# A change to a kernel

A Trainium2 kernel in raw Bass. Each change is traced through the code before it is run; then its result is given, and at the end why.

## The inputs

From the reference program:

~~~python
kernel_name = 'mk_xattn_ffn_d1_seqx_r8_02c0a2'
~~~

The reference program's inputs, by name, type and shape:

~~~text
x: float32 [4, 256, 128]
ctx_512: float32 [4, 64, 64]
L0_xattn_Wk: float32 [128, 128]
L0_xattn_bk: float32 [128]
L0_xattn_Wq: float32 [128, 128]
L0_xattn_bq: float32 [128]
L0_xattn_Wv: float32 [128, 128]
L0_xattn_bv: float32 [128]
L0_xattn_Wck: float32 [64, 128]
L0_xattn_bck: float32 [128]
L0_xattn_Wcq: float32 [128, 128]
L0_xattn_bcq: float32 [128]
L0_xattn_Wcv: float32 [64, 128]
L0_xattn_bcv: float32 [128]
L0_xattn_Wp: float32 [128, 128]
L0_xattn_bp: float32 [128]
L0_ffn_Wr: float32 [128, 32]
L0_ffn_br: float32 [32]
L0_ffn_Wg_s: float32 [128, 64]
L0_ffn_bg_s: float32 [64]
L0_ffn_Wu_s: float32 [128, 64]
L0_ffn_bu_s: float32 [64]
L0_ffn_Wd_s: float32 [64, 128]
L0_ffn_bd_s: float32 [128]
L0_ffn_Wg: float32 [32, 128, 64]
L0_ffn_bg: float32 [32, 64]
L0_ffn_Wu: float32 [32, 128, 64]
L0_ffn_bu: float32 [32, 64]
L0_ffn_Wd: float32 [32, 64, 128]
L0_ffn_bd: float32 [32, 128]
~~~

## The kernel

This version passes the check below. Parts that the changes do not touch are left out, as marked.

~~~python
from contextlib import ExitStack
import concourse.bass as bass
from concourse import mybir
F32 = mybir.dt.float32
F32R = mybir.dt.float32r
BF16 = mybir.dt.bfloat16
ACT = mybir.ActivationFunctionType
ALU = mybir.AluOpType
AX = mybir.AxisListType
P = 128
BATCH, SEQ, C = 4, 256, 128
CTX, CTX_C = 64, 64
HEADS, D = 16, 8
# ... lines 14 to 16 left out
TOKENS = BATCH * SEQ
CTX_KEYS = BATCH * CTX
TILES = TOKENS // P
CHUNK = 512
CHUNKS = TOKENS // CHUNK
PARTS = 3
QUERY_PARTS, KEY_PARTS = (0, 1, 0), (0, 0, 1)
# ... lines 24 to 31 left out
PAIRS = EXPERTS // 2
UNITS = PAIRS + 1
SHARED = PAIRS
# ... lines 35 to 41 left out
LEAD = 6
LAST = 4
WORK = ([(u, c) for c in range(CHUNKS) for u in range(LEAD)]
# ... lines 45 to 48 left out
SLOTS = 6
# ... lines 50 to 55 left out
B_NAT0, B_NATC, B_NAT1, B_ST, B_OUT, B_MISC = 0, 1, 2, 4, 6, 7
B_GATE, B_UP, B_WIDE = 0, 2, 4
B_QKC, B_VALUE, B_BIAS, B_CK = 4, 7, 2, 3
B_CV = B_OUT
FIRST_BATCHES = 2
def build(nc, x, ctx, w, out):
    with ExitStack() as stack:
        def sb(name, shape, dt=F32, until=None):
            return (until or stack).enter_context(nc.sbuf_tensor(name, shape, dt))
        def sem(name):
            return stack.enter_context(nc.semaphore(name))
        psum = stack.enter_context(nc.psum_tensor("psum", [P, 8, CHUNK], F32))
# ... lines 68 to 78 left out
        w_qkv_hi = sb("w_qkv_hi", [P, 5, C], F32R)
# ... lines 80 to 93 left out
        w_ffn_hi = sb("w_ffn_hi", [P, SLOTS, 3, P], F32R)
        w_ffn_lo = sb("w_ffn_lo", [P, SLOTS, 3, P], F32R)
# ... lines 96 to 101 left out
        xT_hi = sb("xT_hi", [P, TOKENS], F32R)
        xT_lo = sb("xT_lo", [P, TOKENS], F32R)
# ... lines 104 to 155 left out
        in_ffn = [sem(f"in_ffn{k}") for k in range(SLOTS)]
# ... lines 157 to 162 left out
        rows_set = sem("rows_set")
# ... lines 164 to 176 left out
        ffn_lo = sem("ffn_lo")
# ... lines 178 to 187 left out
        xT_split = sem("xT_split")
        qkc_split = sem("qkc_split")
        have_value = sem("have_value")
# ... lines 191 to 199 left out
        yT_split = sem("yT_split")
        x1_ready = sem("x1_ready")
        var2_ready = sem("var2_ready")
        x2_normed = sem("x2_normed")
        x2T_split = sem("x2T_split")
        w_r_split = sem("w_r_split")
        b_down_split = sem("b_down_split")
        logits_ready = sem("logits_ready")
        route_ready = sem("route_ready")
        gated_done = sem("gated_done")
        hid_done = sem("hid_done")
# ... lines 211 to 218 left out
        qkc_rounded = sem("qkc_rounded")
# ... lines 220 to 223 left out
        shift_placed = sem("shift_placed")
# ... lines 225 to 229 left out
        routeT_ready = sem("routeT_ready")
        gate_done = sem("gate_done")
# ... lines 232 to 240 left out
        m_qkc = sem("m_qkc")
        m_v = sem("m_v")
# ... lines 243 to 252 left out
        m_gate = sem("m_gate")
# ... lines 254 to 261 left out
        def bank(n, cols=CHUNK):
            return psum[:, n, 0:cols]
        def tokens(b, tile=None):
# ... lines 265 to 273 stand in the diff
                tail_at.setdefault(4 * b + 6 + n, []).append((name, b))
            between_at[4 * b + 8] = [("norm", b)]
            late_at[4 * b + 11] = [("route_turn", b)]
        beside = {(0, "A"): ("attend", STEPS - 1),
                  (0, "B"): ("turn_out", STEPS - 2),
                  (1, "A"): ("x2_turn", BATCH - 2),
                  (1, "B"): ("router", BATCH - 2),
                  (1, "C"): ("turn_out", STEPS - 1),
                  (2, "A"): ("y_turn", BATCH - 1),
                  (2, "B"): ("project", BATCH - 1),
                  (3, "A"): ("route_turn", BATCH - 2),
                  (4, "A"): ("x2_turn", BATCH - 1),
                  (4, "B"): ("router", BATCH - 1),
                  (6, "A"): ("route_turn", BATCH - 1)}
        v_beside = {(0, "B"): ("norm", BATCH - 2),
                    (1, "C"): ("router", BATCH - 2),
                    (2, "A"): ("weights", BATCH - 2),
                    (2, "C"): ("project", BATCH - 1),
                    (3, "B"): ("norm", BATCH - 1),
                    (4, "C"): ("router", BATCH - 1),
# ... lines 294 to 307 stand in the diff
            return hid_lo_done, VECTOR_LO.index(n) + 1
        def routed(n):
            return sum(u != SHARED for u, _ in WORK[:n])
        def rows_of(n):
            return slice(INNER if WORK[n][0] == SHARED else 0, P)
        HALF = CHUNK // 2
        HALVES = (slice(0, HALF), slice(HALF, CHUNK))
        block = stack.enter_context(nc.Block())
        def rows_of_part(part):
            return slice(part, SHIFT_ROW, PARTS)
# ... lines 318 to 321 left out
        def place_keys(eng, b, g, parts=range(PARTS)):
            mine = slice(PART * g, PART * (g + 1))
            for part in parts:
                half = KEY_PARTS[part]
                eng.dma_start(key_rows[rows_of_part(part), b % 2, g, :].bitcast(F32),
                              keys[mine, half, tokens(b)].bitcast(F32)).then_inc(keys_of(b, g)[0], 16)
        def place_queries(eng, b, g, parts=range(PARTS)):
            mine = slice(PART * g, PART * (g + 1))
            for part in parts:
                half = QUERY_PARTS[part]
                eng.dma_start(query_rows[rows_of_part(part), b % 2, g, :, :].bitcast(F32),
                              queries[mine, half, b, :, :].bitcast(F32)).then_inc(placed_q[b % 2][g], 16)
        def place_ctx_keys(eng, g):
            for part, half in enumerate(KEY_PARTS):
                eng.dma_start(ckey_rows[rows_of_part(part), g, :].bitcast(F32),
                              ckeys[PART * g:PART * (g + 1), half, :].bitcast(F32)).then_inc(placed_ck[g], 16)
# ... lines 338 to 341 left out
        def ckey_block(g, j):
            return (ckey_blocks[0:ROWS, g, :, j, :],
                    ckey_rows[0:ROWS, g, :].rearrange("p (b k) -> p b k", b=BATCH).bitcast(F32),
                    head_mask[0:ROWS, j:j + 1])
        def place_batch(sp, b):
            sp.wait_ge(qkc_rounded, 3 * b + 1)
            sp.wait_ge(qkc_split, 3 * b + 1)
            for g in range(GROUPS):
# ... lines 350 to 355 left out
                if g == 0:
                    sp.wait_ge(qkc_rounded, 3 * b + 3)
                    sp.wait_ge(qkc_split, 3 * b + 3)
                place_queries(sp, b, g)
        def load_unit(sp, u):
            slot = u % SLOTS
            if u >= SLOTS:
                sp.wait_ge(ffn_lo, u - SLOTS + 1)
# ... lines 364 to 374 left out
        def _(sp):
# ... lines 376 to 396 left out
            sp.wait_ge(rows_set, 1)
            sp.wait_ge(qkc_rounded, 1)
            place_keys(sp, 0, 0, (0, 1))
            sp.wait_ge(qkc_split, 1)
            place_keys(sp, 0, 0, (2,))
            sp.wait_ge(qkc_split, 3)
# ... lines 403 to 425 left out
        def _(pool):
# ... lines 427 to 435 left out
            pool.memset(key_rows[:, :, :, :].bitcast(F32), -1.0).then_inc(rows_set, 1)
# ... lines 437 to 456 left out
            pool.wait_ge(qkc_rounded, 1)
            pool.wait_ge(qkc_split, 1)
# ... lines 459 to 496 left out
            def split_unit(u):
                k = u % SLOTS
                pool.wait_ge(ffn_rounded, u + 1)
                ins = pool.tensor_tensor(w_ffn_lo[:, k, :, :], w_ffn[:, k, :, :], w_ffn_hi[:, k, :, :].bitcast(F32),
                                         ALU.subtract).then_inc(ffn_lo, 1)
# ... lines 502 to 510 left out
            def tail(name, b):
                if name == "project":
                    pool.wait_ge(var2_ready, b + 1)
                    pool.tensor_tensor(rstd[:, 2 * b:2 * b + 2], var_eps[:, 2 * b:2 * b + 2], minus_half[:, 0:2],
                                       ALU.pow).then_inc(have_rstd, 1)
            for i in range(STEPS):
# ... lines 517 to 526 left out
                for name, b in tail_at.get(i, ()):
                    tail(name, b)
# ... lines 529 to 539 left out
                if i < BATCH:
# ... lines 541 to 543 left out
                if ROUND_STEP <= i < ROUND_STEP + SLOTS:
# ... lines 545 to 547 left out
            def lower_half(n):
                pool.wait_ge(hid_rounded, n + 1)
                if n >= 3:
# ... lines 551 to 562 stand in the diff
            act.dma_start(w_ctx[:, 0, :], w["Wck"]).then_inc(in_w_ck, 16)
            for name, r0 in (("bq", BIAS_Q), ("bcq", BIAS_CQ)):
                act.dma_start(qkc_bias[r0 - BIAS_Q:r0 - BIAS_Q + 1, :], row(w[name])).then_inc(in_q_bias, 16)
            def expand(i):
                b, g = divmod(i, GROUPS)
                if i == 0:
                    act.wait_ge(have_mask, 1)
                act.wait_ge(*keys_of(b, g))
                if i >= RING:
                    act.wait_ge(m_st, 4 * (i - RING) + 4)
                for j in (2, 3):
                    blocks, rows, mine = key_block(i, j)
                    act.activation(blocks, rows, ACT.Identity, scale=mine).then_inc(a_blocks_set, 1)
# ... lines 576 to 583 left out
            act.copy(ctxT[:, :, 1, :], psum[0:CTX_C, B_VALUE, 0:CTX_KEYS]
                     .rearrange("p (b k) -> p b k", b=BATCH)).then_inc(have_ctxT2, 1)
            act.wait_ge(in_w_kq, 32)
            for n in (1, 0):
                ins = act.copy(w_qkv_hi[:, n, :], w_qkv[:, n, :])
            ins.then_inc(w_qkv_rounded, 1)
            def round_x(b):
                act.wait_ge(t_x, b + 1)
# ... lines 592 to 598 stand in the diff
            for b in range(FIRST_BATCHES):
                if b == 0:
                    act.wait_ge(in_w_cqv, 32)
                    act.copy(w_qkv_hi[:, 2:4, :], w_qkv[:, 2:4, :]).then_inc(w_qkv_rounded, 1)
                    act.wait_ge(have_bias_cols, 1)
                    act.wait_ge(m_ck, 1)
                    act.activation(ckeys[:, 0, :], bank(B_CK, CTX_KEYS), ACT.Identity,
# ... lines 606 to 621 stand in the diff
                act.copy(query_rows[SHIFT_ROW:ROWS, b % 2, g, :, :],
                         psum[0:GROUP, B_MISC, :].rearrange("p (s n) -> p s n", s=2)).then_inc(shift_placed, 1)
            def exps(i, parts):
                if i >= 2:
                    act.wait_ge(m_out, i - 1)
                for c in parts:
                    act.wait_ge(m_st, 4 * i + c + 1)
                    act.activation(probs[:, i % 2, c, :], bank(B_ST + c % 2), ACT.Exp,
                                   scale=SCALE).then_inc(exp_done, 1)
            def copy_out(i):
# ... lines 632 to 634 left out
                act.copy(o_sb[:, i % 2, :], bank(B_OUT)).then_inc(o_copied, 1)
            def round_unit(u):
                k = u % SLOTS
                act.wait_ge(in_ffn[k], 48 * (u // SLOTS + 1))
                if u >= SLOTS:
                    act.wait_ge(m_down, LAST_USE[u - SLOTS] + 1)
                act.copy(w_ffn_hi[:, k, :, :], w_ffn[:, k, :, :]).then_inc(ffn_rounded, 1)
            def tail(name, b):
# ... lines 643 to 650 stand in the diff
                if name == "x2_turn":
                    act.wait_ge(t_x2, b + 1)
                    copy_hi(xT_hi[:, tokens(b)], bank(B_MISC, SEQ), x2T_rounded)
                if name == "route_turn":
                    act.wait_ge(t_route, b + 1)
                    act.copy(routeT[:, tokens(b)], bank(B_MISC, SEQ)).then_inc(routeT_ready, 1)
            def tail_rest(name, b):
                if name == "router":
                    act.wait_ge(logits_ready, b + 1)
                    act.activation(exp_neg[:, :, :], logits[:, :, :], ACT.Exp, scale=-1.0).then_inc(exp_neg_ready, 1)
# ... lines 661 to 667 stand in the diff
            for t in range(*NORM_GROUPS[2]):
                norm(t)
            expand(2)
            for i in range(STEPS):
# ... lines 672 to 675 left out
                if i + 3 < STEPS:
                    expand(i + 3)
                if i == 6:
                    act.wait_ge(in_w_p, 16)
                    act.copy(w_qkv_hi[:, 4, :], w_qkv[:, 4, :]).then_inc(w_qkv_rounded, 1)
# ... lines 681 to 684 left out
                if ROUND_STEP <= i < ROUND_STEP + SLOTS:
# ... lines 686 to 692 left out
                for name, b in tail_at.get(i, ()):
                    tail(name, b)
                if i:
                    copy_out(i - 1)
                for name, b in tail_at.get(i, ()):
                    tail_rest(name, b)
                for name, b in late_at.get(i, ()):
                    tail(name, b)
            def left_over(n, slot):
# ... lines 702 to 704 left out
                tail(name, b)
                name, b = v_beside.get((n, slot), ("", 0))
                if name == "router":
                    tail_rest(name, b)
            act.wait_ge(have_ffn_bias, 1)
            for k in range(2):
                for g in range(GROUPS):
                    act.wait_ge(*keys_of(BATCH - 2 + k, g))
# ... lines 713 to 717 left out
            for n in range(ITEMS + 1):
                if n < ITEMS:
                    u, _ = WORK[n]
                    act.wait_ge(m_gate, n + 1)
                    if n >= 3:
                        if WORK[n - 3][0] == SHARED:
                            act.wait_ge(hid_done, n - 2)
# ... lines 725 to 727 left out
                    for part in (slice(0, CHUNK),) if n < LAST_ITEM else HALVES:
                        act.activation(gate[rows_of(n), n % 3, part], psum[of, B_GATE + n % 2, part], ACT.Silu,
                                       bias=bias_cols[of, BIAS_GATE + u:BIAS_GATE + u + 1]).then_inc(gate_done, 1)
                left_over(n, "A")
                if 1 <= n <= LAST_ITEM:
                    act.wait_ge(hid_done, n)
# ... lines 734 to 741 left out
                if n == CHUNK_DONE[0] + 3:
                    act.wait_ge(m_down, CHUNK_DONE[0] + 1)
                    act.copy(ffnT[:, :], bank(6)).then_inc(ffnT_copied, 1)
            for h, part in enumerate(HALVES):
                act.wait_ge(last_hid, h + 1)
                if h == 0:
                    act.wait_ge(m_down, LAST_ITEM - 2)
                act.copy(hid_hi[INNER:P, LAST_ITEM % 3, part],
                         hid[INNER:P, LAST_ITEM % 3, part]).then_inc(last_hi, 1)
            act.wait_ge(m_down, ITEMS)
            act.wait_ge(t_ffn, 1)
            for part in HALVES:
                act.copy(ffnT[:, part], bank(7)[:, part]).then_inc(ffnT_copied, 1)
        @block.vector
        def _(dve):
# ... lines 757 to 771 left out
            def stats_of(k):
                dve.wait_ge(in_x[k], 16)
                norm_stats(x_sb, slice(*NORM_GROUPS[k]), var_ready)
# ... lines 775 to 779 left out
            def expand(i):
                b, g = divmod(i, GROUPS)
                dve.wait_ge(*keys_of(b, g))
                if i >= RING:
                    dve.wait_ge(m_st, 4 * (i - RING) + 4)
                for j in (0, 1):
                    blocks, rows, mine = key_block(i, j)
                    dve.tensor_scalar(blocks, rows, mine, None, ALU.mult).then_inc(v_blocks_set, 1)
# ... lines 788 to 792 left out
            def lo_weights(n):
                return dve.tensor_tensor(w_qkv_lo[:, n, :], w_qkv[:, n, :], w_qkv_hi[:, n, :].bitcast(F32),
# ... lines 795 to 803 left out
            dve.tensor_copy(ctxT[:, :, 0, :],
                            psum[0:CTX_C, B_VALUE, 0:CTX_KEYS].rearrange("p (b k) -> p b k", b=BATCH)
# ... lines 806 to 810 left out
                dve.tensor_tensor(dst, src, which, ALU.add).then_inc(done, 1)
            def split_x(b):
                dve.wait_ge(xT_rounded, b + 1)
                lo_half(xT_lo[:, tokens(b)], bank(b % 2, SEQ), xT_hi[:, tokens(b)], xT_split)
            def split_qkc(b, n):
                bias = ORDER[n][1]
                dve.wait_ge(qkc_rounded, 3 * b + n + 1)
                dve.scalar_tensor_tensor(out=projected(b, n, 1), in0=product_bank(b, n),
                                         scalar=bias_cols[:, bias:bias + 1],
                                         in1=projected(b, n, 0).bitcast(F32),
                                         op0=ALU.add, op1=ALU.subtract).then_inc(qkc_split, 1)
            def values(b):
                dve.wait_ge(m_v, b + 1)
                if b == 0:
# ... lines 825 to 831 stand in the diff
            stats_of(1)
            dve.wait_ge(t_bias, 1)
            dve.tensor_copy(bias_cols[:, BIAS_Q:BIAS_ROWS],
                            bank(B_BIAS, 4)).then_inc(have_bias_cols, 1)
            dve.wait_ge(w_qkv_rounded, 2)
            lo_weights(2)
            lo_half(w_qkv_lo[:, 3, :], w_qkv[:, 3, :], w_qkv_hi[:, 3, :], w_qkv_split)
            dve.wait_ge(ck_rounded, 1)
            dve.scalar_tensor_tensor(out=ckeys[:, 1, :], in0=bank(B_CK, CTX_KEYS),
                                     scalar=bias_cols[:, BIAS_CK:BIAS_CK + 1], in1=ckeys[:, 0, :].bitcast(F32),
                                     op0=ALU.add, op1=ALU.subtract).then_inc(ck_split, 1)
            split_qkc(0, 0)
            norm(1)
            split_qkc(0, 1)
            split_qkc(0, 2)
# ... lines 847 to 850 left out
            values(0)
            def cvalues():
                dve.wait_ge(m_cv, 1)
                dve.wait_ge(zeroed, 3)
                for h in range(2):
                    rows = slice(CTX * h, CTX * (h + 1))
                    src = psum[rows, B_CV, :].rearrange("p (b q e d) -> p b q e d", b=BATCH, e=2, d=D)[:, :, :, h, :]
                    wide = b_wide[rows, 1, :].rearrange("p (q e d) -> p q e d", e=2, d=D)[:, :, h, :]
                    value_add(cvalue[rows, :, :, 32 * h:32 * h + D], src,
                              wide.unsqueeze(1).to_broadcast([CTX, BATCH, HEADS // 2, D]), have_cvalue)
            def maxima(i, outputs=-1):
# ... lines 862 to 864 left out
                def tile_0():
                    dve.tensor_reduce(to[:, 0, :], bank(B_NAT0).rearrange("p (j k) -> p j k", j=GROUP),
                                      AX.X, ALU.max).then_inc(max_done, 1)
                def tile_1():
                    dve.tensor_reduce(to[:, 1, :],
                                      psum[:, B_NAT1:B_NAT1 + 2, :].rearrange("p k (j c) -> p j k c", j=GROUP),
                                      AX.XY, ALU.max).then_inc(max_done, 1)
                def context():
                    dve.tensor_reduce(to[:, 2:4, :],
                                      bank(B_NATC).rearrange("p (t j k) -> p t j k", t=2, j=GROUP),
                                      AX.X, ALU.max).then_inc(max_done, 1)
                dve.wait_ge(m_nat, 3 * i + 1)
                tile_0()
# ... lines 878 to 883 stand in the diff
                dve.wait_ge(m_nat, 3 * i + 2)
                context()
                for name, b in between_at.get(i - 2, ()):
# ... lines 887 to 891 left out
            def normalize(i):
                turned = bank(B_MISC).rearrange("p (j d) -> p j d", d=32)
# ... lines 894 to 899 left out
                   .then_inc(normalized, 1)
            def tail(name, b):
                mine = slice(2 * b, 2 * b + 2)
# ... lines 903 to 910 stand in the diff
                if name == "project":
                    dve.wait_ge(m_proj, b + 1)
                    dve.wait_ge(have_x_bp, b + 1)
                    dve.tensor_tensor(x1[:, mine, :], bank(B_MISC, SEQ).rearrange("p (t c) -> p t c", t=2),
                                      x_sb[:, mine, :], ALU.add).then_inc(x1_ready, 1)
                if name == "x2_turn":
                    dve.wait_ge(x2T_rounded, b + 1)
                    lo_half(xT_lo[:, tokens(b)], bank(B_MISC, SEQ), xT_hi[:, tokens(b)],
                            x2T_split)
                if name == "router":
                    dve.wait_ge(m_router, b + 1)
                    dve.tensor_tensor(logits[:, :, :], bank(B_MISC, 2 * EXPERTS).rearrange("p (t e) -> p t e", t=2),
                                      b_r[:, :].unsqueeze(1).to_broadcast([P, 2, EXPERTS]),
                                      ALU.add).then_inc(logits_ready, 1)
            def tail_rest(name, b):
                mine = slice(2 * b, 2 * b + 2)
                if name == "project":
                    dve.wait_ge(x1_ready, b + 1)
                    norm_stats(x1, mine, var2_ready)
                if name == "router":
# ... lines 931 to 938 left out
            def long_part(name, b):
                mine = slice(2 * b, 2 * b + 2)
# ... lines 941 to 962 left out
            dve.wait_ge(t_ffn_bias, 1)
            dve.tensor_copy(bias_cols[:, 0:2 * UNITS],
                            psum[:, B_BIAS, GROUP:GROUP + 2 * UNITS]).then_inc(have_ffn_bias, 1)
# ... lines 966 to 972 stand in the diff
            rest = slice(*NORM_GROUPS[2])
            dve.wait_ge(have_rstd, 3)
            dve.scalar_tensor_tensor(out=neg_mean[:, rest], in0=moments[:, rest, 0], scalar=-1.0, in1=rstd[:, rest],
                                     op0=ALU.mult, op1=ALU.mult).then_inc(have_neg_mean, 1)
            expand(1)
            expand_ctx(1)
            maxima(1)
            expand(2)
            cvalues()
            for i in range(STEPS):
                if i + 3 < STEPS:
                    expand(i + 3)
# ... lines 985 to 990 left out
                for name, b in tail_at.get(i, ()):
                    tail(name, b)
                if ("router", (i - 10) // 4) in tail_at.get(i - 1, ()):
                    long_part("weights", (i - 10) // 4)
# ... lines 995 to 1004 stand in the diff
                    dve.wait_ge(w_r_rounded, 1)
                    lo_half(w_r_lo[:, :], w_r[:, :], w_r_hi[:, :], w_r_split)
                    dve.wait_ge(b_down_rounded, 1)
                    lo_half(b_down_lo[:, :], b_down[:, :], b_down_hi[:, :], b_down_split)
            def residual(c, part, turned, done):
                first = (CHUNK * c + part.start) // P
                tiles = slice(first, first + (part.stop - part.start) // P)
# ... lines 1012 to 1014 left out
            def left_over(n, slot):
# ... lines 1016 to 1021 left out
                tail(name, b)
# ... lines 1023 to 1026 left out
            def lower_half(n):
                dve.wait_ge(hid_rounded, n + 1)
                dve.wait_ge(m_down, n - 2)
                k, rows = n % 3, rows_of(n)
                lo_half(hid_lo[rows, k, :], hid[rows, k, :], hid_hi[rows, k, :], hid_lo_done)
            for n in range(ITEMS):
# ... lines 1033 to 1035 left out
                u, _ = WORK[n]
                if u != SHARED:
                    dve.wait_ge(m_up, routed(n + 1))
                    dve.wait_ge(gate_done, n + 1)
                    dve.scalar_tensor_tensor(out=gated[:, n % 3, :], in0=bank(B_UP + n % 2),
# ... lines 1041 to 1049 left out
                if u != SHARED:
                    dve.wait_ge(m_wide, routed(n + 1))
                    dve.wait_ge(gated_done, routed(n + 1))
                    dve.tensor_tensor(hid[:, n % 3, :], gated[:, n % 3, :], bank(B_WIDE + n % 2),
                                      ALU.mult).then_inc(hid_done, 1)
                else:
                    for h, part in enumerate((slice(0, CHUNK),) if n < LAST_ITEM else HALVES):
                        dve.wait_ge(gate_done, n + 1 + h)
                        dve.scalar_tensor_tensor(out=hid[INNER:P, n % 3, part],
# ... lines 1059 to 1061 left out
                                                 ).then_inc(hid_done if n < LAST_ITEM else last_hid, 1)
                left_over(n, "C")
            lower_half(LAST_ITEM - 1)
            k = LAST_ITEM % 3
            for h, part in enumerate(HALVES):
                dve.wait_ge(last_hi, h + 1)
                if h == 0:
                    dve.wait_ge(m_down, LAST_ITEM - 2)
                lo_half(hid_lo[INNER:P, k, part], hid[INNER:P, k, part], hid_hi[INNER:P, k, part], last_lo)
            residual(0, slice(0, CHUNK), bank(6), 1)
            for h, part in enumerate(HALVES):
                residual(1, part, bank(h, HALF), 2 + h)
# ... lines 1074 to 1080 left out
        def _(pe):
            misc_read = []
            def take_misc(reader, count):
                if misc_read:
                    pe.wait_ge(*misc_read.pop())
                if reader:
                    misc_read.append((reader, count))
            def product3(dst, w_hi, w_lo, x_hi, x_lo, start=True, stop=True):
                pe.matmul(dst, w_hi, x_hi, start=start, stop=False, skip_group_check=True)
                pe.matmul(dst, w_hi, x_lo, start=False, stop=False, skip_group_check=True)
                return pe.matmul(dst, w_lo, x_hi, start=False, stop=stop, skip_group_check=True)
            def turn_x(b):
                if b >= 2:
                    pe.wait_ge(xT_split, b - 1)
                for k in range(2):
                    pe.wait_ge(x_normed, 2 * b + k + 1)
                    ins = pe.transpose(psum[:, b % 2, P * k:P * (k + 1)], x1[:, 2 * b + k, :], ident[:, :])
                ins.then_inc(t_x, 1)
            def project(b):
# ... lines 1100 to 1114 stand in the diff
                         xT_hi[:, tokens(b)], xT_lo[:, tokens(b)]).then_inc(m_qkc, 1)
# ... lines 1116 to 1122 stand in the diff
                for _ in range(count):
                    pe.matmul(bank(to), fill[:, 0:P], fill[:, :], start=True, stop=True, skip_group_check=True)
            pe.wait_ge(fill_set, 1)
            run_idle(5, B_OUT)
            pe.wait_ge(have_ident, 1)
            pe.wait_ge(in_ctx, 16)
# ... lines 1129 to 1137 stand in the diff
                      stop=True).then_inc(m_ck, 1)
            pe.wait_ge(in_q_bias, 32)
            pe.wait_ge(in_k_bias, 32)
            pe.transpose(bank(B_BIAS, 4), qkc_bias[:, :], ident[0:4, 0:4]).then_inc(t_bias, 1)
            project(0)
            pe.wait_ge(ck_split, 1)
            run_idle(3, B_CK)
            turn_x(1)
# ... lines 1146 to 1153 stand in the diff
                    ins = pe.matmul(psum[:, B_CV, C * b:C * (b + 1)], ctxT[:, b, :, :], w_ctx[:, 1, :], start=True,
                                    stop=True)
                ins.then_inc(m_cv, 1)
            def natural(i):
# ... lines 1158 to 1161 left out
                else:
                    pe.wait_ge(xT_split, FIRST_BATCHES)
# ... lines 1164 to 1176 left out
                def tile_1():
                    masked(bank(B_NAT1), 1, 0)
                    masked(bank(B_NAT1 + 1), 1, 1).then_inc(m_nat, 1)
                masked(bank(B_NAT0), 0, 0).then_inc(m_nat, 1)
# ... lines 1181 to 1188 left out
                for t in range(2):
                    ins = pe.matmul(psum[:, B_NATC, SEQ * t:SEQ * (t + 1)],
                                    query_rows[0:KR, b % 2, g, 1, P * t:P * (t + 1)],
                                    ckey_blocks[0:KR, g, b, :, :], start=True, stop=True)
                ins.then_inc(m_nat, 1)
# ... lines 1194 to 1201 stand in the diff
                ins.then_inc(t_max, 1)
            def scores(i, c):
                b, g = divmod(i, GROUPS)
                if c == 0:
                    pe.wait_ge(shift_placed, i + 1)
# ... lines 1207 to 1209 left out
                if c < 2:
                    for j in range(2):
                        ins = pe.matmul(psum[:, to, SEQ * j:SEQ * (j + 1)],
                                        key_blocks[0:ROWS, i % RING, 2 * c + j, 0:P],
                                        query_rows[0:ROWS, b % 2, g, 0, :], start=True, stop=True)
                if c == 2:
                    for j in range(GROUP):
                        ins = pe.matmul(psum[:, to, P * j:P * (j + 1)], key_blocks[0:ROWS, i % RING, j, P:SEQ],
                                        query_rows[0:ROWS, b % 2, g, 0, P:SEQ], start=True, stop=True)
                if c == 3:
                    for j in range(2):
                        ins = pe.matmul(psum[:, to, SEQ * j:SEQ * (j + 1)],
# ... lines 1222 to 1224 left out
            def attend_self(i):
# ... lines 1226 to 1230 left out
                pe.wait_ge(have_value, b + 1)
                pe.wait_ge(selected, 2 * i + 1)
                for j in range(GROUP):
                    pe.matmul(psum[32 * j:32 * j + D + 1, B_OUT, 0:SEQ], value[:, 2 * b, GROUP * g + j, :],
                              probs[:, i % 2, j // 2, SEQ * (j % 2):SEQ * (j % 2 + 1)], start=True, stop=False,
                              skip_group_check=True)
                pe.wait_ge(selected, 2 * i + 2)
                for j in range(GROUP):
                    pe.matmul(psum[32 * j:32 * j + D + 1, B_OUT, P:SEQ], value[:, 2 * b + 1, GROUP * g + j, :],
                              probs[:, i % 2, 2, P * j:P * (j + 1)], start=False, stop=True, skip_group_check=True)
            def attend_context(i):
                b, g = divmod(i, GROUPS)
                pe.wait_ge(exp_done, 4 * i + 4)
                for j in range(2):
                    ins = pe.matmul(psum[64 * j:64 * j + 32 + D + 1, B_OUT, SEQ:2 * SEQ],
                                    cvalue[:, b, 2 * g + j, :], probs[:, i % 2, 3, SEQ * j:SEQ * (j + 1)],
                                    start=False, stop=True, skip_group_check=True)
                ins.then_inc(m_out, 1)
            def turn_out(i):
                pe.wait_ge(o_copied, i + 1)
                take_misc(normalized, i + 1)
                for n in range(4):
                    ins = pe.transpose(psum[:, B_MISC, P * n:P * (n + 1)], o_sb[:, i % 2, P * n:P * (n + 1)],
# ... lines 1254 to 1271 stand in the diff
                    for t in range(2):
                        ins = pe.transpose(psum[:, B_MISC, P * t:P * (t + 1)], y_nat[:, b % 2, t, :], ident[:, :])
                    ins.then_inc(t_y, 1)
                if name == "project":
                    pe.wait_ge(yT_split, b + 1)
                    pe.wait_ge(w_qkv_split, 3)
                    for t in range(2):
                        mine = slice(P * t, P * (t + 1))
                        ins = product3(psum[:, B_MISC, mine], yT_hi[:, mine], yT_lo[:, mine], w_qkv_hi[:, 4, :],
                                       w_qkv_lo[:, 4, :])
                    ins.then_inc(m_proj, 1)
                if name == "x2_turn":
                    pe.wait_ge(x2_normed, 2 * b + 2)
                    for t in range(2):
                        ins = pe.transpose(psum[:, B_MISC, P * t:P * (t + 1)], x2_norm[:, t, :], ident[:, :])
                    ins.then_inc(t_x2, 1)
                if name == "router":
                    pe.wait_ge(x2T_split, b + 1)
                    pe.wait_ge(w_r_split, 1)
                    for t in range(2):
                        ins = product3(psum[:, B_MISC, EXPERTS * t:EXPERTS * (t + 1)], xT_hi[:, tokens(b, t)],
                                       xT_lo[:, tokens(b, t)], w_r_hi[:, :], w_r_lo[:, :])
                    ins.then_inc(m_router, 1)
                if name == "route_turn":
                    pe.wait_ge(route_ready, b + 1)
                    for t in range(2):
# ... lines 1298 to 1304 stand in the diff
                if i == 0:
                    pe.wait_ge(qkc_split, 3 * FIRST_BATCHES)
                scores(i, 0)
                scores(i, 1)
                if i == 0:
                    context_values()
# ... lines 1311 to 1325 left out
                for name, b in tail_at.get(i, ()):
                    tail(name, b)
                if i:
                    attend_context(i - 1)
                for name, b in late_at.get(i, ()):
                    tail(name, b)
            def left_over(n, slot):
                name, b = beside.get((n, slot), ("", 0))
                if name == "attend":
                    attend_self(b)
                    attend_context(b)
                elif name == "turn_out":
# ... lines 1338 to 1358 stand in the diff
                            pe.wait_ge(gated_done, routed(n - 1))
                        product3(bank(B_UP + n % 2), w_ffn_hi[:, k, 1, :], w_ffn_lo[:, k, 1, :], xT_hi[:, cols],
                                 xT_lo[:, cols]).then_inc(m_up, 1)
                    left_over(n, "B")
                    if u == 0:
                        pe.wait_ge(routeT_ready, 2 * c + 2)
                    if u != SHARED:
                        if n >= 2:
# ... lines 1367 to 1372 stand in the diff
                    k = u % SLOTS
                    cols = slice(c * CHUNK, (c + 1) * CHUNK)
                    y = bank(6 + c)
                    rows = rows_of(m)
                    if u == 0:
                        if c:
                            take_misc(None, 0)
                        pe.matmul(y, b_down_hi[:, :], routeT[:, cols], start=True, stop=False, skip_group_check=True)
                        pe.matmul(y, b_down_lo[:, :], routeT[:, cols], start=False, stop=False, skip_group_check=True)
                    if m < LAST_ITEM:
                        pe.wait_ge(*lo_done(m))
                        product3(y, w_ffn_hi[rows, k, 2, :], w_ffn_lo[rows, k, 2, :], hid_hi[rows, m % 3, :],
                                 hid_lo[rows, m % 3, :], start=False, stop=u == UNITS - 1).then_inc(m_down, 1)
                    else:
                        for h, part in enumerate(HALVES):
                            pe.wait_ge(last_lo, h + 1)
                            ins = product3(y[:, part], w_ffn_hi[rows, k, 2, :], w_ffn_lo[rows, k, 2, :],
# ... lines 1390 to 1392 left out
                if n == CHUNK_DONE[0] + 4:
                    turn_ffn(pe, slice(0, CHUNK), bank(6), 1)
            for h, part in enumerate(HALVES):
                turn_ffn(pe, part, bank(h), 2 + h)
# ... lines 1397 to 1417 left out
~~~

## The check

Each version is built for the chip and then run in the instruction-level simulator with its race detector on. The run must end, and the outputs must be finite and agree with the reference within bounds. A version can fail by a data race, a semaphore race, a deadlock, NaN or inf, wrong values, a read of memory that it has not written, or a refusal by the build. The simulator fills memory that was never written with NaN and refuses most reads of bytes that still belong to an earlier tile.

## Change 1, to the kernel above

~~~diff
--- before.py
+++ after.py
@@ -265,9 +265,11 @@
             lo = b * SEQ + (tile or 0) * P
             return slice(lo, lo + (SEQ if tile is None else P))
         TAIL = ("y_turn", "project", "x2_turn", "router")
-        tail_at = {0: [("x_pair", FIRST_BATCHES)], 1: [("qkc", 6)], 2: [("qkc", 8)],
-                   3: [("qkc", 9)], 4: [("qkc", 10)], 5: [("qkc", 11)]}
-        late_at = {1: [("qkc", 7)], 2: [("values", 2)], 3: [("values", 3)]}
+        tail_at = {0: [("x_pair", FIRST_BATCHES)]}
+        for b in range(FIRST_BATCHES, BATCH):
+            tail_at[2 * b - 3] = [("keys_queries", b)]
+            tail_at[2 * b - 2] = [("context_values", b)]
+        late_at = {}
         between_at = {}
         for b in range(BATCH - 1):
             for n, name in enumerate(TAIL):
@@ -294,14 +296,20 @@
                     (5, "A"): ("weights", BATCH - 1)}
         assert max(beside) <= (LEAD, "A")
         LAST_ITEM = ITEMS - 1
-        POOL_LO = [*range(8)]
+        POOL_LO = [*range(8), LAST_ITEM - 2]
         VECTOR_LO = [n for n in range(LAST_ITEM) if n not in POOL_LO]
         def projected(b, n, half):
             if n == 0:
                 return keys[:, half, tokens(b)]
             return queries[:, half, b, n - 1, :]
         def product_bank(b, n):
-            return bank(B_QKC + n if b < FIRST_BATCHES else B_MISC, SEQ)
+            if b < FIRST_BATCHES:
+                return bank(B_QKC + n, SEQ)
+            half = n % 2
+            return psum[:, B_MISC, SEQ * half:SEQ * (half + 1)]
+        def value_bank(b):
+            half = b >= FIRST_BATCHES
+            return psum[:, B_VALUE, SEQ * half:SEQ * (half + 1)]
         def lo_done(n):
             if n in POOL_LO:
                 return pool_lo_done, POOL_LO.index(n) + 1
@@ -551,12 +559,13 @@
                     pool.wait_ge(m_down, n - 2)
                 pool.tensor_tensor(hid_lo[:, n % 3, :], hid[:, n % 3, :], hid_hi[:, n % 3, :].bitcast(F32),
                                    ALU.subtract).then_inc(pool_lo_done, 1)
-            for n in POOL_LO:
+            for n in POOL_LO[:-1]:
                 if ("project", BATCH - 1) in [beside.get((n, slot)) for slot in "ABC"]:
                     tail("project", BATCH - 1)
                 lower_half(n)
             for u in range(SLOTS, UNITS):
                 split_unit(u)
+            lower_half(POOL_LO[-1])
         @block.scalar
         def _(act):
             act.dma_start(ctx_sb[:, :, :], ctx.rearrange("(h a) k c -> (a k) h c", a=2)).then_inc(in_ctx, 16)
@@ -592,7 +601,7 @@
                 copy_hi(xT_hi[:, tokens(b)], bank(b % 2, SEQ), xT_rounded)
             def round_qkc(b, n):
                 bias = ORDER[n][1]
-                act.wait_ge(m_qkc, 3 * b + n + 1)
+                act.wait_ge(m_qkc, 3 * b + max(n, b >= FIRST_BATCHES) + 1)
                 act.activation(projected(b, n, 0), product_bank(b, n), ACT.Identity,
                                bias=bias_cols[:, bias:bias + 1]).then_inc(qkc_rounded, 1)
             round_x(0)
@@ -606,16 +615,14 @@
                                    bias=bias_cols[:, BIAS_CK:BIAS_CK + 1]).then_inc(ck_rounded, 1)
                 for n in range(3):
                     round_qkc(b, n)
-                    if b == 0 and n == 2:
-                        act.wait_ge(rows_set, 1)
-                        act.wait_ge(qkc_rounded, 3)
-                        place_queries(act, 0, 0, (0, 2))
-                    if b == 1 and n == 0:
-                        expand(0)
                 if b == 0:
+                    act.wait_ge(rows_set, 1)
+                    act.wait_ge(qkc_rounded, 3)
+                    place_queries(act, 0, 0, (0, 2))
                     round_x(1)
-                if b == 1:
+                    expand(0)
                     expand_ctx(0)
+                    expand(1)
             def shift(i):
                 b, g = divmod(i, GROUPS)
                 act.wait_ge(t_max, i + 1)
@@ -643,8 +650,12 @@
                 if name == "x_pair":
                     act.wait_ge(t_x, b + 1)
                     copy_hi(xT_hi[:, CHUNK:TOKENS], bank(B_MISC), xT_rounded)
-                if name == "qkc":
-                    round_qkc(b // 3, b % 3)
+                if name == "keys_queries":
+                    round_qkc(b, 0)
+                    round_qkc(b, 1)
+                if name == "context_values":
+                    act.wait_ge(m_v, b + 1)
+                    round_qkc(b, 2)
                 if name == "y_turn":
                     act.wait_ge(t_y, b + 1)
                     copy_hi(yT_hi[:, :], bank(B_MISC, SEQ), yT_rounded)
@@ -661,7 +672,6 @@
             def norm(t):
                 act.activation(x1[:, t, :], x_sb[:, t, :], ACT.Identity, scale=rstd[:, t:t + 1],
                                bias=neg_mean[:, t:t + 1]).then_inc(x_normed, 1)
-            expand(1)
             shift(0)
             expand_ctx(1)
             act.wait_ge(have_neg_mean, 1)
@@ -825,7 +835,7 @@
                     dve.wait_ge(in_wide, 32)
                     dve.wait_ge(zeroed, 1)
                 value_add(value[:, 2 * b:2 * b + 2, :, 0:D],
-                          bank(B_VALUE, SEQ).rearrange("p (t h d) -> p t h d", t=2, h=HEADS),
+                          value_bank(b).rearrange("p (t h d) -> p t h d", t=2, h=HEADS),
                           b_wide[:, 0, :].rearrange("p (h d) -> p h d", h=HEADS).unsqueeze(1)
                           .to_broadcast([P, 2, HEADS, D]), have_value)
             split_x(0)
@@ -878,6 +888,7 @@
                 if i == 0:
                     dve.wait_ge(m_nat, 2)
                     tile_1()
+                    values(1)
                     dve.wait_ge(m_nat, 3)
                     context()
                     return
@@ -903,8 +914,12 @@
                 if name == "x_pair":
                     dve.wait_ge(xT_rounded, b + 1)
                     lo_half(xT_lo[:, CHUNK:TOKENS], bank(B_MISC), xT_hi[:, CHUNK:TOKENS], xT_split)
-                if name == "qkc":
-                    split_qkc(b // 3, b % 3)
+                if name == "keys_queries":
+                    split_qkc(b, 0)
+                    split_qkc(b, 1)
+                if name == "context_values":
+                    split_qkc(b, 2)
+                    values(b)
                 if name == "y_turn":
                     dve.wait_ge(yT_rounded, b + 1)
                     lo_half(yT_lo[:, :], bank(B_MISC, SEQ), yT_hi[:, :], yT_split)
@@ -966,7 +981,6 @@
             dve.wait_ge(have_mask, 1)
             expand(0)
             expand_ctx(0)
-            values(1)
             maxima(0)
             for n in range(3):
                 split_qkc(1, n)
@@ -995,10 +1009,7 @@
                 for name, b in tail_at.get(i, ()):
                     tail_rest(name, b)
                 for name, b in late_at.get(i, ()):
-                    if name == "values":
-                        values(b)
-                    if name == "qkc":
-                        tail(name, b)
+                    tail(name, b)
                 if i == 6:
                     dve.wait_ge(w_qkv_rounded, 3)
                     lo_half(w_qkv_lo[:, 4, :], w_qkv[:, 4, :], w_qkv_hi[:, 4, :], w_qkv_split)
@@ -1100,15 +1111,17 @@
                 pe.wait_ge(xT_split, b + 1)
                 if b == 0:
                     pe.wait_ge(w_qkv_split, 1)
+                if b:
+                    pe.wait_ge(have_value, b)
+                    project_values(b)
                 for n in range(3):
                     if b:
                         pe.wait_ge(qkc_split, 3 * (b - 1) + n + 1)
                     if b == 0 and n == 2:
                         pe.wait_ge(w_qkv_split, 2)
                     project_qkc(b, n)
-                if b:
-                    pe.wait_ge(have_value, b)
-                project_values(b)
+                if b == 0:
+                    project_values(b)
             def project_qkc(b, n):
                 tensor = ORDER[n][0]
                 product3(product_bank(b, n), w_qkv_hi[:, tensor, :], w_qkv_lo[:, tensor, :],
@@ -1116,7 +1129,7 @@
             def project_values(b):
                 for k in range(2):
                     t = tokens(b, k)
-                    ins = product3(psum[:, B_VALUE, P * k:P * (k + 1)], xT_hi[:, t], xT_lo[:, t], w_qkv_hi[:, 3, :],
+                    ins = product3(value_bank(b)[:, P * k:P * (k + 1)], xT_hi[:, t], xT_lo[:, t], w_qkv_hi[:, 3, :],
                                    w_qkv_lo[:, 3, :])
                 ins.then_inc(m_v, 1)
             def run_idle(count, to):
@@ -1129,9 +1142,9 @@
             for h in range(2):
                 ins = pe.transpose(psum[0:CTX_C, B_VALUE, P * h:P * (h + 1)], ctx_sb[:, h, :], ident[:, :])
             ins.then_inc(t_ctx, 1)
-            run_idle(3, B_OUT)
+            run_idle(4, B_OUT)
             turn_x(0)
-            run_idle(1, B_OUT)
+            run_idle(2, B_OUT)
             pe.wait_ge(have_ctxT, 1)
             pe.wait_ge(in_w_ck, 16)
             pe.matmul(bank(B_CK, CTX_KEYS), w_ctx[:, 0, :], ctxT[:, :, 0, :], start=True,
@@ -1146,8 +1159,7 @@
             pe.wait_ge(in_small, 64)
             pe.transpose(psum[:, B_BIAS, GROUP:GROUP + 2 * UNITS], bias_rows[:, :],
                          ident[0:2 * UNITS, 0:2 * UNITS]).then_inc(t_ffn_bias, 1)
-            run_idle(5, B_CK)
-            project(1)
+            run_idle(8, B_CK)
             def context_values():
                 pe.wait_ge(in_w_cv, 16)
                 for b in range(BATCH):
@@ -1194,8 +1206,12 @@
                 if i:
                     tile_1()
             def turn_max(i):
+                if i == 0:
+                    pe.wait_ge(have_value, FIRST_BATCHES)
+                take_misc(shift_placed, i + 1)
+                if i < 4:
+                    run_idle(2, B_MISC)
                 pe.wait_ge(max_done, 3 * i + 3)
-                take_misc(shift_placed, i + 1)
                 for n in range(4):
                     ins = pe.matmul(psum[0:GROUP, B_MISC, P * n:P * (n + 1)], row_max[:, i % 2, n, :],
                                     ident_r[:, :], start=True, stop=True)
@@ -1254,18 +1270,21 @@
                                        ident[:, :])
                 ins.then_inc(t_out, 1)
             def tail(name, b):
-                take_misc({"x_pair": xT_split, "qkc": qkc_split, "values": have_value, "y_turn": yT_split, "project": x1_ready,
-                           "x2_turn": x2T_split, "router": logits_ready,
-                           "route_turn": routeT_ready}[name], b + 1)
+                reader = {"x_pair": xT_split, "keys_queries": qkc_split, "context_values": have_value, "y_turn": yT_split, "project": x1_ready,
+                          "x2_turn": x2T_split, "router": logits_ready,
+                          "route_turn": routeT_ready}[name]
+                take_misc(reader, 3 * b + 2 if name == "keys_queries" else b + 1)
                 if name == "x_pair":
                     pe.wait_ge(x_normed, TILES)
                     for k in range(2 * b, TILES):
                         ins = pe.transpose(psum[:, B_MISC, P * (k % 4):P * (k % 4 + 1)], x1[:, k, :], ident[:, :])
                     ins.then_inc(t_x, 1)
-                if name == "qkc":
+                if name == "keys_queries":
                     pe.wait_ge(xT_split, FIRST_BATCHES + 1)
-                    project_qkc(b // 3, b % 3)
-                if name == "values":
+                    project_qkc(b, 0)
+                    project_qkc(b, 1)
+                if name == "context_values":
+                    project_qkc(b, 2)
                     project_values(b)
                 if name == "y_turn":
                     pe.wait_ge(y_added, 4 * b + 4)
@@ -1298,7 +1317,7 @@
                         ins = pe.transpose(psum[:, B_MISC, P * t:P * (t + 1)], route[:, b % 2, t, :], ident[:, :])
                     ins.then_inc(t_route, 1)
             natural(0)
-            pe.wait_ge(have_value, FIRST_BATCHES)
+            project(1)
             turn_max(0)
             natural(1)
             for i in range(STEPS):
@@ -1338,21 +1357,27 @@
                     turn_out(b)
                 elif name:
                     tail(name, b)
+            def project_gate(n):
+                u, c = WORK[n]
+                k = u % SLOTS
+                cols = slice(c * CHUNK, (c + 1) * CHUNK)
+                if u == 0:
+                    pe.wait_ge(x2T_split, 2 * c + 2)
+                pe.wait_ge(ffn_lo, u + 1)
+                if n >= 2:
+                    pe.wait_ge(gate_done, n - 1)
+                    if WORK[n - 2][0] == SHARED:
+                        pe.wait_ge(hid_done, n - 1)
+                product3(bank(B_GATE + n % 2), w_ffn_hi[:, k, 0, :], w_ffn_lo[:, k, 0, :], xT_hi[:, cols],
+                         xT_lo[:, cols]).then_inc(m_gate, 1)
             pe.wait_ge(b_down_split, 1)
             for n in range(ITEMS + 2):
                 if n < ITEMS:
                     u, c = WORK[n]
                     k = u % SLOTS
                     cols = slice(c * CHUNK, (c + 1) * CHUNK)
-                    if u == 0:
-                        pe.wait_ge(x2T_split, 2 * c + 2)
-                    pe.wait_ge(ffn_lo, u + 1)
-                    if n >= 2:
-                        pe.wait_ge(gate_done, n - 1)
-                        if WORK[n - 2][0] == SHARED:
-                            pe.wait_ge(hid_done, n - 1)
-                    product3(bank(B_GATE + n % 2), w_ffn_hi[:, k, 0, :], w_ffn_lo[:, k, 0, :], xT_hi[:, cols],
-                             xT_lo[:, cols]).then_inc(m_gate, 1)
+                    if n < LAST_ITEM:
+                        project_gate(n)
                     left_over(n, "A")
                     if u != SHARED:
                         if n >= 2:
@@ -1367,6 +1392,8 @@
                             pe.wait_ge(hid_done, n - 1)
                         pe.matmul(bank(B_WIDE + n % 2), spread[:, u, :], routeT[:, cols], start=True,
                                   stop=True).then_inc(m_wide, 1)
+                if n == LAST_ITEM - 1:
+                    project_gate(LAST_ITEM)
                 if n >= 2:
                     m = n - 2
                     u, c = WORK[m]
~~~

### Trace

1. The diff, hunk by hunk.
 - `tail_at`/`late_at`: batches 2 and 3 get `keys_queries` at steps 1 and 3, `context_values` at steps 2 and 4; `late_at` starts empty.
 - `POOL_LO` gains `LAST_ITEM - 2`; `product_bank` gives halves of bank 7 for b >= 2; new `value_bank` (bank 7, half 0 or 1).
 - Pool: last `lower_half` after the `split_unit` loop.
 - ACT: `round_qkc` waits for a higher `m_qkc`; `expand(0)`, `expand_ctx(0)`, `expand(1)` move before batch 1's rounding; tails renamed.
 - DVE: `values(1)` moves into `maxima(0)`; tails renamed; late loop calls `tail`.
 - PE: `project(1)` moves behind `natural(0)`, values first; idle matmul counts; `turn_max` waits reordered, idle matmuls into bank 7; tails renamed; `project_gate` factored out, the last one issued one item early.

2. Tail table. For b=2 the keys are 1 and 2, for b=3 they are 3 and 4; `TAIL` begins at 4*0+6 = 6, so no entry is overwritten. PE, ACT and DVE each have branches for both new names; Pool acts only on "project". DVE's late loop now calls `tail("route_turn", b)`, and DVE's `tail` has no such branch, so nothing is emitted. The rename is consistent.

3. Does the start-up deadlock with `natural(0)` before `project(1)`? PE's `natural(0)` needs key blocks, rows and context blocks for step 0. ACT now runs `round_qkc(0,0..2)`, `place_queries`, `round_x(1)`, `expand(0)`, `expand_ctx(0)`, `expand(1)`, then `round_qkc(1,n)`. `round_x(1)` wants `t_x` 2, from `turn_x(1)`, which PE issues before `natural(0)`. DVE reaches `expand(0)`, `expand_ctx(0)`, `maxima(0)` without needing `project(1)`.

4. Could the context keys sit behind `place_batch(1)` on a queue? That helper waits `qkc_split` 4, and DVE, in both versions, raises it only after its own `expand_ctx(0)`. A placement of group 0 behind it would already have deadlocked the old order. For `expand(1)` the wait is `keys_of(0, 1)`; the placing lines are partly left out, though Pool's visible waits ahead of that region are `qkc_rounded` 1 and `qkc_split` 1, both batch 0. No visible line ties it to batch 1.

5. `maxima(0)`: DVE waits `m_nat` 1, 2, then `values(1)` waits `m_v` 2. PE finishes all three `m_nat` increments of `natural(0)` before `project(1)`, whose waits are `xT_split` 2, `have_value` 1, then `qkc_split` 1, 2, 3: all earlier DVE work. `m_v` becomes 2 first, then `m_qkc` 4 to 6. DVE goes on with `context()`, giving `max_done` 3. `turn_max(0)` waits `have_value` 2 and `max_done` 3, both reachable. ACT rounds batch 1 then reaches `shift(0)`. The chain has no cycle.

6. Which PSUM reads did the old position of `project(1)` protect for `natural(0)`? Its waits were `xT_split` 2, `qkc_split` 1 to 3 and `have_value` 1. Banks 0 and 1 were read by `split_x`; `natural` itself shows `pe.wait_ge(xT_split, FIRST_BATCHES)`. Bank 2 is read by the `have_ffn_bias` copy, which stands before DVE's `expand(0)`; the blocks `natural(0)` reads come after it. Bank 3 is covered by `pe.wait_ge(ck_split, 1)`. Batch 0's values stay in bank 7, which `natural(0)` does not write.

7. Bank 7 around step 0: `project_values(1)` overwrites batch 0's values after `have_value` 1. `turn_max(0)` runs `run_idle(2, B_MISC)` only after `pe.wait_ge(have_value, FIRST_BATCHES)`. For i = 1 to 3 the idle matmuls follow `take_misc`, which waits for the last reader. Bank 6 of batch 1 is read before `context_values` because `qkc_split` 6 is awaited at step 0.

8. Tails with b=2. PE writes half 0, then half 1, and `m_qkc` goes to 7, 8. Does the second `first_mm` damage the first half? The Trainium skill's PSUM page says it clears bits over the bank, not data, and the first group is finished. ACT waits 3*2 + max(0, True) + 1 = 8 before its first read, so no TensorE write meets a read. `qkc_split` reaches 8 = 3b+2 for the next `take_misc`. In `context_values`, ACT waits `m_v` 3, DVE's `split_qkc(2,2)` waits `qkc_rounded` 9, then `values(2)` raises `have_value` to 3 = b+1. Waiting on `have_value` covers the `split_qkc` read ahead of it on DVE's strict FIFO, just as unsignalled `lo_weights(2)` is covered by the next increment.

9. A remaining question in `keys_queries`: ACT raises `qkc_rounded` to 7 after reading half 0, then reads half 1 while DVE's `split_qkc(2,0)` may read half 0. Both are reads of one bank and the same quadrants, and the PSUM page counts read against read as a collision on silicon. Nothing orders them. They touch disjoint columns and neither writes. Whether the detector flags two reads is not stated. The kernel also copies `ctxT` halves out of one bank on DVE and on ACT, but ACT's wait there is left out, so it does not settle the matter. For b=3 the same pair recurs. This stays an open risk.

10. `values` for b >= 2: `value_bank` gives columns 256:512, [P, 256], and the rearrange is unchanged. PE writes `value_bank(b)[:, P*k:P*(k+1)]`, the same columns. Shapes agree.

11. Pool's last `lower_half(LAST_ITEM - 2)`. `lo_done` yields `pool_lo_done` 9, and Pool issues it ninth. It waits `hid_rounded` n+1 and `m_down` n-2, so slot n%3 was consumed by item n-3. `split_unit` ahead of it needs only `ffn_rounded`. Is the item a full-row one? The last item is SHARED (`hid_hi[INNER:P, LAST_ITEM % 3, part]`); WORK's tail is left out, but LAST = 4 suggests item LAST_ITEM - 2 is routed. DVE's test choosing which items it lowers is left out as well; `VECTOR_LO` excludes the item, and its indexing remains consistent.

12. `project_gate(LAST_ITEM)` at n = LAST_ITEM-1 keeps every wait: `ffn_lo` of the shared unit, and `gate_done` LAST_ITEM-1, meaning item LAST_ITEM-2 has left that bank. ACT's Silu for that item depends on gates already issued. `m_gate` still rises in item order, and the loop skips it at n = LAST_ITEM. Down product m = LAST_ITEM-3 follows it and nothing ACT needs for the Silu waits on that product.

13. Weighing. Counts, bank reuse and start-up order all close on printed lines. The riskiest new access is the paired half-bank use of bank 7: TensorE against ACT is closed by the `max(n, b >= FIRST_BATCHES)` wait and `act.wait_ge(m_v, b + 1)`. The concurrent ACT and DVE reads remain the one possible bank-conflict report; next come the left-out placement and DVE selection lines. A pass is the likelier forecast.

Verdict before the run: it passes the check (chance of passing: 70 in 100).

### Result

The version failed with a data race.

~~~text
PsumBankConflict: PSUM bank conflict (core 0): DVE READ(psum) and the earlier Activation READ(psum) both use PSUM bank 7, partitions 0-31, and nothing orders them: the earlier instruction is Activation instruction #51 and engine DVE is only synchronized with Activation instructions through #50.
Prior Instruction I-651 : ACT Activation wait:S[m_qkc]>=8 out=[dt.float32r@queries_set+1024:[[4096, 128], [1, 256]]] in=[dt.float32@psum_set+3840:[[4096, 128], [1, 256]], dt.float32@bias_cols_set+34:[[38, 128], [1, 1]], 1, 0] func=ActivationFunctionType.Identity  update:S[qkc_rounded]++1
Current Instruction I-1391 : DVE TensorScalarPtr wait:S[qkc_rounded]>=7 out=[dt.float32r@keys_set+1536:[[2048, 128], [1, 256]]] in=[dt.float32@psum_set+3584:[[4096, 128], [1, 256]], dt.float32@bias_cols_set+35:[[38, 128], [1, 1]], dt.float32@keys_set+512:[[2048, 128], [1, 256]]] op0=AluOpType.add reverse0=False op1=AluOpType.subtract reverse1=False apply_transpose=False is_tensor_scalar_addr=False is_scalar_tensor_tensor=True is_tensor_tensor_scan=False negate_second_output=False  update:S[qkc_split]++1
~~~

## Trying a fix

Step 9 names this fault: instruction I-651 is `round_qkc(2, 1)`, reading bank 7 at 3840; I-1391 is `split_qkc(2, 0)`, reading it at 3584 after only `qkc_rounded` >= 7. DVE must wait for count 8, which orders both ACT reads first, for batch 3 too.

~~~diff
--- before.py
+++ after.py
@@ -825,5 +825,5 @@
             def split_qkc(b, n):
                 bias = ORDER[n][1]
-                dve.wait_ge(qkc_rounded, 3 * b + n + 1)
+                dve.wait_ge(qkc_rounded, 3 * b + max(n, b >= FIRST_BATCHES) + 1)
                 dve.scalar_tensor_tensor(out=projected(b, n, 1), in0=product_bank(b, n),
                                          scalar=bias_cols[:, bias:bias + 1],
~~~

For batches 2 and 3, DVE's first bank 7 read now follows counts 8 and 11, so both ACT reads are over. ACT raises them without waiting for DVE's splits, so no cycle arises. Batches 0 and 1 keep their counts, and `context_values` still waits for 9 and 12. What remains is a fault hidden behind this one, in left-out WORK or key placement lines. Chance of passing: 84 in 100.

The patched version passed the check.

The run confirms that the raised wait cures the fault in the checked program; the patched version was not run on a chip. Only the count for n = 0 changes, from 7 to 8 for batch 2 and from 10 to 11 for batch 3. It gives up the overlap of DVE's first subtraction with ACT's second read, which was the collision itself. The halves of bank 7 and the paired products stay.

## Why change 1 failed

The rule is in the message and in the Trainium skill's PSUM page: two engines on one bank × quadrant collide, reads against reads and disjoint columns included.

Before the change, later batches put one product at a time in bank 7, and `take_misc` with `qkc_split` stood before the next; batches 0 and 1 use a bank per product. By that page a run on a chip would go wrong if the reads overlap: status 1004 and mostly wrong reader data.

The trace in hindsight. Step 9 found the exact pair and the rule, then left it as an open risk: "They touch disjoint columns and neither writes. Whether the detector flags two reads is not stated." Neither remark excuses it, since the PSUM page counts ScalarE-read with VectorE-read as a collision at disjoint columns. The printed lines settled the rest: `round_qkc` increments after each half, and DVE's threshold for n = 0 was met after the first.

The step's own "Nothing orders them" should have decided the forecast as a failure. The `ctxT` copies, whose ACT wait is left out, were no evidence either way.

Step 13 says that bank reuse closes "on printed lines", which is false, and it contradicts itself, since it then names the ACT and DVE reads as the one possible bank conflict left and still forecasts a pass. The patched version closes that pair, and its pass bears out steps 3 to 5 on the start-up order.

To carry over. When a change packs two products into one PSUM bank, check every pair of engines that access it in the same 32-partition quadrant, disjoint columns included: a reader released after the other engine's first half can collide with that engine's read of the second half.
